# A change to a kernel

A Trainium2 kernel in raw Bass. Each change is traced through the code before it is run; then its result is given, and at the end why.

## The inputs

From the reference program:

~~~python
kernel_name = 'mk_conv_attn_hybrid_d2_conv_nchw128_r4_519542'
~~~

The reference program's inputs, by name, type and shape:

~~~text
x: float32 [8, 32, 16, 16]
L0_conv_offset_w: float32 [18, 32, 3, 3]
L0_conv_offset_b: float32 [18]
L0_conv_weight: float32 [32, 32, 3, 3]
L0_conv_bias: float32 [32]
L1_attn_W_in: float32 [32, 128]
L1_attn_W_delta: float32 [64, 64]
L1_attn_W_B: float32 [64, 64]
L1_attn_W_C: float32 [64, 64]
L1_attn_W_out: float32 [64, 32]
L1_attn_A: float32 [64, 64]
L1_attn_D: float32 [64]
L1_ffn_ffn_w1: float32 [33, 19, 32, 128]
L1_ffn_ffn_b1: float32 [33, 19, 128]
L1_ffn_ffn_w2: float32 [33, 19, 128, 32]
L1_ffn_ffn_b2: float32 [33, 19, 32]
L1_ffn_wq: float32 [33, 19, 32, 32]
L1_ffn_wk: float32 [33, 19, 32, 32]
L1_ffn_wv: float32 [33, 19, 32, 32]
L1_ffn_wo: float32 [33, 19, 32, 32]
L1_ffn_attn_mask: bool [33, 19]
L1_ffn_ffn_mask: bool [33, 19]
~~~

## The kernel

This version passes the check below. Parts that the changes do not touch are left out, as marked.

~~~python
from contextlib import ExitStack
import concourse.bass as bass
from concourse import mybir
B, C, HW = 8, 32, 256
SIDE = 16
PAIRS, HALVES = 4, 2
TAPS = 9
OFFS = 2 * TAPS
DI = 64
LAYERS, OPS, HID = 33, 19, 128
TOK = HALVES * HW
SEQ = PAIRS * HW
# ... lines 13 to 18 stand in the diff
        out[name] = (at, at + size)
# ... lines 20 to 29 stand in the diff
    AX = mybir.AxisListType
    SCALE = 1.0 / C ** 0.5
    ctx = ExitStack()
    with ctx:
        def sb(name, shape, dt=f32):
            return ctx.enter_context(nc.sbuf_tensor(name, shape, dt))
# ... lines 36 to 43 stand in the diff
        row0_picks = sb("row0_picks", [128, GROUPS * 128], bf16)
        zero_bf = sb("zero_bf", [128, BANK], bf16)
        chosen = sb("chosen", [128, 3 * PER - 1])
# ... lines 47 to 63 stand in the diff
        stats = sb("stats", [128, HALVES, 6])
# ... lines 65 to 76 stand in the diff
        xpad = region("conv", HALVES * PADDED * PADDED).rearrange("p (b y x) -> p b y x", b=HALVES, y=PADDED)
        xn = region("conv", TOK)
        off = region("conv", TOK)
        hat = region("conv", 8 * HATS).rearrange("p (i c o y) -> p i c o y", i=8, c=8, o=6)
# ... lines 81 to 98 stand in the diff
        qs, ks, vs, ot, ri_wide, ri_turned = (region("ffn", TOK) for _ in range(6))
        es = [region("ffn", 1024).rearrange("p (c k) -> p c k", c=4) for _ in range(2)]
        pt = [region("ffn", 1024) for _ in range(2)]
        mx = region("ffn", 16)
        nm = region("ffn", 16)
# ... lines 104 to 110 stand in the diff
        stepno = sb("stepno", [1, 2 * LAYERS])
        tab = sb("tab", [1, OPS * 3 * LAYERS])
        cand = sb("cand", [1, 3 * LAYERS])
        best = sb("best", [1, 4])
        cur = sb("cur", [1, 1])
        ctl = sb("ctl", [1, 4], i32)
        first_hid = sb("first_hid", [128, 1])
        ps = ctx.enter_context(nc.psum_tensor("ps", [128, 8 * BANK], f32))
        def bank(i, n=1):
# ... lines 120 to 132 stand in the diff
        gn_var, gn_sd, xn_ready = map(sem, ["gn_var", "gn_sd", "xn_ready"])
        off_done, off_ready, offT_done, hat_diff, hat_ready = map(
            sem, ["off_done", "off_ready", "offT_done", "hat_diff", "hat_ready"])
        z_done, z_ready = map(sem, ["z_done", "z_ready"])
        samp_made = [sem(f"samp_made{j}") for j in range(3)]
        samp_turned, turned_ready, chunk_summed, conv_done = map(
            sem, ["samp_turned", "turned_ready", "chunk_summed", "conv_done"])
        ln_in, ln_cen, ln_sq, ln_var, ln_sd, ln_out = map(
            sem, ["ln_in", "ln_cen", "ln_sq", "ln_var", "ln_sd", "ln_out"])
        ln_inv, ln_turned = sem("ln_inv"), sem("ln_turned")
        delta_done, xs_done, b_done, gate_in_done, c_done = map(
            sem, ["delta_done", "xs_done", "b_done", "gate_in_done", "c_done"])
        xs_ready, gate_ready, row0_picks_ready = sem("xs_ready"), sem("gate_ready"), sem("row0_picks_ready")
        part_rest, bx_ready, c_ready = map(sem, ["part_rest", "bx_ready", "c_ready"])
# ... lines 147 to 154 stand in the diff
        late_scanned, late_prod_ready = sem("late_scanned"), sem("late_prod_ready")
        h_ready, row_done, ctl_step, ctl_words, ctl_ready, ctl_read, held = map(
            sem, ["h_ready", "row_done", "ctl_step", "ctl_words", "ctl_ready", "ctl_read", "held"])
        w_attn_in, w_up_in, w_down_in = sem("w_attn_in"), sem("w_up_in"), sem("w_down_in")
        bd_ready, qkv_done, qv_ready, k_ready, score_done, max_ready, exp_done, probT_done, probT_ready = map(
            sem, ["bd_ready", "qkv_done", "qv_ready", "k_ready", "score_done", "max_ready", "exp_done", "probT_done",
                  "probT_ready"])
        pv_done, ri_wide_ready, ri_turn_done, ri_turned_ready, head_ready, attn_out, attn_step = map(
            sem, ["pv_done", "ri_wide_ready", "ri_turn_done", "ri_turned_ready", "head_ready", "attn_out", "attn_step"])
        relu_table, exp_table = sem("relu_table"), sem("exp_table")
        up_done, act_relu, down_done, step_over = map(sem, ["up_done", "act_relu", "down_done", "step_over"])
        first_up_done, first_relu = sem("first_up_done"), sem("first_relu")
        fin_ready = [sem(f"fin_ready{half}") for half in range(HALVES)]
        out_stored = sem("out_stored")
# ... lines 169 to 179 left out
        def column_half(c):
            return slice(c * BANK, (c + 1) * BANK)
# ... lines 182 to 189 left out
        def store(eng, half):
            eng.dma_start(out[half], fin[:, half * HW:(half + 1) * HW]).then_inc(out_stored, 16)
# ... lines 192 to 196 left out
                eng.reg_mov(r, 0)
            return regs
        @block.sync
# ... lines 200 to 208 stand in the diff
            sp.dma_start(stepno[:, :], steps).then_inc(ctl_in, 16)
            for p, groups in ((0, (0, 1)), (1, (0, 1)), (2, (0, 1)), (0, (2,)), (1, (2,)), (2, (2,)),
                              (0, (3,)), (1, (3,)), (2, (3,))):
                sp.wait_ge(part_ready[p], 2)
                for g in groups:
                    sp.dma_start(stack[32 * p:32 * p + 32, g * SEQ:(g + 1) * SEQ],
                                 pieces[p][32 * g:32 * g + 32, :]).then_inc(stack_in[g], 16)
            regs = control_registers(sp, "sp")
            steps_done, _, _ = counters(sp, "sp")
            layer, op = regs[0], regs[1]
            sp.wait_ge(ctl_ready, 1)
            load_control(sp, regs)
            with sp.While(lambda: sp.snap(layer) < LAYERS):
# ... lines 222 to 224 left out
                at = sp.snap(sp.snap(layer) * OPS + sp.snap(op), min_val=0, max_val=LAYERS * OPS - 1)
                sp.dma_start(wup, w_up[bass.ds(at, 1), :, :].rearrange("o c n -> (o c) n").unsqueeze(0)
                             .broadcast_to([PAIRS, C, HID + 1])).then_inc(w_up_in, 16)
                sp.dma_start(wdn, w_down[bass.ds(at, 1), :, :].rearrange("o c n -> (o c) n")).then_inc(w_down_in, 16)
# ... lines 229 to 232 left out
            sp.wait_ge(fin_ready[0], 1)
            store(sp, 0)
            sp.wait_ge(out_stored, 16 * HALVES)
        @block.gpsimd
        def _(pool_e):
            pool_e.memset(ones[:, :], 1.0).then_inc(table_input, 1)
# ... lines 239 to 245 stand in the diff
                               .broadcast_to([96, HALVES, PER, DI])).then_inc(picks_ready, 1)
            pool_e.wait_ge(const_in, 16)
            onehot = part["onehot"].rearrange("p (b w) -> p b w", b=HALVES)
            pool_e.tensor_copy(chosen[:, 0:2 * PER - 1], onehot[:, 0, :]).then_inc(chosen_ready, 1)
            pool_e.tensor_copy(chosen[:, 2 * PER - 1:], onehot[:, 1, PER - 1:]).then_inc(chosen_ready, 1)
# ... lines 251 to 280 stand in the diff
                act.activation(unused[:, 0:1], ones[:, :], function).then_inc(act_step, 1)
                act.wait_ge(act_step, n)
            act.wait_ge(table_input, 1)
            bring_in(ACT.Sqrt, 1)
            act.wait_ge(eps_set, 1)
            act.wait_ge(gn_var, 2)
            act.activation(gsd[:, :], mv[:, :, 1], ACT.Sqrt, bias=eps[:, :]).then_inc(gn_sd, 1)
            def evacuate_filters(n):
                half, side = divmod(n, 2)
                for two in range(2):
                    act.wait_ge(z_done, 2 * n + two + 1)
                    act.activation(zs[:, half, 2 * two:2 * two + 2, side, :], bank(3 + 2 * two, 2)
                                   .rearrange("p (q k) -> p q k", q=2)[:, :, 0:TAPS * C], ACT.Copy).then_inc(z_ready, 1)
# ... lines 294 to 303 left out
            for it in range(HALVES * ROWS):
                for j in range(3):
                    if it:
                        act.wait_ge(chunk_summed, 3 * (it - 1) + j + 1)
                    for side in range(2):
                        s = 2 * j + side
                        act.wait_ge(samp_turned, 6 * it + s + 1)
                        act.activation(sampT[j][:, 2 * side:2 * side + 2].rearrange("p q h n -> p (q h n)"),
                                       bank(2 + 2 * (s % 3), 2), ACT.Copy).then_inc(turned_ready, 1)
                    if j == 0 and 0 < it < HALVES * ROWS - 1:
                        hats(it + 1)
            def layer_norm(n):
                act.wait_ge(ln_cen, n + 1)
                act.activation(sq[:, :], bank(1), ACT.Square).then_inc(ln_sq, 1)
# ... lines 318 to 326 stand in the diff
            for c in range(2):
# ... lines 328 to 356 stand in the diff
            act.wait_ge(ctl_ready, 1)
            load_control(act, regs)
            with act.While(lambda: act.snap(regs[0]) < LAYERS):
                act.reg_add(steps_done, steps_done, 1)
                with act.If(act.snap(regs[2]) > 0):
                    a = act.snap(attns)
                    at = act.snap(act.snap(regs[0]) * OPS + act.snap(regs[1]), min_val=0, max_val=LAYERS * OPS - 1)
                    act.dma_start(wat, w_attn[bass.ds(at, 1), :, :].rearrange("o c n -> (o c) n").unsqueeze(0)
                                  .broadcast_to([PAIRS, C, 128])).then_inc(w_attn_in, 16)
                    act.activation(unused[:, 1:2], ones[:, :], ACT.Exp).then_inc(exp_table, 1)
                    act.wait_ge(exp_table, a + 1)
                    act.wait_ge(qkv_done, 3 * a + 1)
                    act.activation(qs, bank(0), ACT.Copy).then_inc(qv_ready, 1)
                    act.wait_ge(qkv_done, 3 * a + 3)
                    act.activation(vs, bank(2), ACT.Copy).then_inc(qv_ready, 1)
# ... lines 372 to 401 left out
        def _(dve):
# ... lines 403 to 408 left out
            dve.wait_ge(x_in, 16 * HALVES)
# ... lines 410 to 419 left out
            for half in range(HALVES):
                dve.tensor_scalar(xpad[:, half, 1:1 + SIDE, 1:1 + SIDE],
                                  xq[:, half * HW:(half + 1) * HW].rearrange("p (y x) -> p y x", y=SIDE),
                                  mv[:, half, 0:1], grs[:, half:half + 1], ALU.subtract, ALU.mult)\
                   .then_inc(xn_ready, 1)
            dve.wait_ge(xn_ready, HALVES)
            dve.tensor_copy(xn.rearrange("p (b y x) -> p b y x", b=HALVES, y=SIDE),
# ... lines 427 to 433 stand in the diff
                pos = bank(1)[:, half * HW:(half + 1) * HW].rearrange("p (c o) -> p c o", c=8)[:, :, 6 * kk:6 * kk + 6]
                v = hat[:, i, :, :, :]
                dve.tensor_tensor(v, pos.unsqueeze(3).broadcast_to([128, 8, 6, SIDE]),
                                  part["level"].unsqueeze(1).unsqueeze(1).broadcast_to([128, 8, 6, SIDE]),
# ... lines 438 to 440 left out
                dve.scalar_tensor_tensor(flat, flat, -1.0, flat, ALU.mult, ALU.max).then_inc(hat_abs, 1)
# ... lines 442 to 449 left out
            dve.tensor_scalar(t1[:, :], bank(0), part["conv_b"], None, ALU.add).then_inc(ln_in, 1)
# ... lines 451 to 479 left out
            dve.wait_ge(xs_ready, 1)
            dve.wait_ge(b_done, 2)
            dve.tensor_tensor(bx, xs, bank(0, 2), ALU.mult).then_inc(bx_ready, 1)
# ... lines 483 to 525 stand in the diff
                    step(ins)
            settle()
            layer_norm(1, h).then_inc(h_ready, 1)
# ... lines 529 to 531 left out
            def next_step(n):
# ... lines 533 to 542 left out
                dve.scalar_tensor_tensor(v, stepno[:, 0:LAYERS].unsqueeze(1).broadcast_to([1, 3, LAYERS]), cur[:, 0:1],
                                         tab[:, bass.ds(op * (3 * LAYERS), 3 * LAYERS)]
                                         .rearrange("p (s l) -> p s l", s=3), ALU.is_gt, ALU.mult).then_inc(ctl_step, 1)
# ... lines 546 to 621 left out
        def _(pe):
            def quad(q):
                return slice(C * q, C * q + C)
# ... lines 625 to 630 left out
            def filters(n):
                half, side = divmod(n, 2)
# ... lines 633 to 662 left out
            def turn(it, j):
                pe.wait_ge(samp_made[j], it + 1)
                for side in range(2):
# ... lines 666 to 668 left out
                    for q in range(2):
                        for hh in range(2):
                            for t in range(2):
                                at = q * BANK + hh * HW + t * 128
# ... lines 673 to 691 left out
            pe.matmul(bank(0), zero_bf[:, 0:128], zero_bf[:, :], start=False, stop=True).then_inc(conv_done, 1)
            def layer_norm(n, src):
                pe.wait_ge(ln_in, n + 1)
                pe.matmul(bank(1), part["centre"], src[:, :], start=True, stop=True).then_inc(ln_cen, 1)
# ... lines 696 to 703 left out
                for c in range(4):
                    ins = pe.transpose(bank(2)[:, c * 128:(c + 1) * 128], inv_wide[:, c * 128:(c + 1) * 128], ident)
                ins.then_inc(ln_turned, 1)
            layer_norm(0, t1)
# ... lines 708 to 714 stand in the diff
                    ins = pe.matmul(bank(4, 2)[DI * half:DI * half + DI, q * HW:(q + 1) * HW],
# ... lines 716 to 733 stand in the diff
                        if g == 0:
                            pe.wait_ge(part_ready[p], c + 1)
                        ins = pe.matmul(slot(g)[:, column_half(c)], row0_picks[:, g * 128:(g + 1) * 128],
                                        pieces[p][:, column_half(c)], start=p == 0, stop=p == 2)
# ... lines 738 to 743 stand in the diff
                    pe.wait_ge(c_ready, 1)
                if e >= SLOTS:
                    pe.wait_ge(scanned, e - SLOTS + 1)
# ... lines 747 to 750 left out
                    pe.wait_ge(stack_in[g], 16 * 3)
                for c in range(2):
# ... lines 753 to 792 stand in the diff
            steps_done, attns, ffns = counters(pe, "pe")
            def first_token(n):
                pe.wait_ge(h_ready, n)
                pe.matmul(bank(3)[0:1, 0:32], h[:, 0:1], ident[:, 0:C], start=True, stop=True).then_inc(row_done, 1)
# ... lines 797 to 800 left out
            with pe.While(lambda: pe.snap(regs[0]) < LAYERS):
                pe.reg_add(steps_done, steps_done, 1)
                keep_warm(10)
                with pe.If(pe.snap(regs[2]) > 0):
# ... lines 805 to 808 left out
                    for w in range(2):
                        pe.matmul(bank(w), wbd[:, w, :], h[:, :], start=True, stop=True).then_inc(qkv_done, 1)
# ... lines 811 to 826 left out
                    def turn_probabilities(q):
# ... lines 828 to 830 left out
                        for half in range(HALVES):
                            for kt in range(2):
                                for t in range(2):
                                    at = ((half * 2 + kt) * 2 + t) * 128
# ... lines 835 to 891 left out
def _constants(np):
    level = np.arange(SIDE, dtype=np.float32)
    grid = np.zeros((PAIRS, C, HALVES, SIDE, SIDE), np.float32)
    for k in range(TAPS):
        kh, kw = divmod(k, 3)
        grid[:, 2 * k] = (level - 1 + kh)[:, None]
        grid[:, 2 * k + 1] = (level - 1 + kw)[None, :]
    centre = np.eye(128, dtype=np.float32) - np.kron(np.eye(PAIRS, dtype=np.float32),
                                                     np.full((C, C), 1.0 / C, np.float32))
    pairs = np.kron(np.eye(PAIRS, dtype=np.float32), np.full((C, 1), 1.0 / C, np.float32))
    onehot = np.zeros((HALVES, DI, HALVES, 2 * PER - 1), np.float32)
# ... lines 903 to 910 stand in the diff
        out[:, a:b] = parts[name]
    return out
def kernel(**inputs):
# ... lines 914 to 918 left out
    def quad_rows(a):
        return np.tile(a, (PAIRS, 1))
    def block_diagonal(a, n):
        out = np.zeros((n, a.shape[0], n, a.shape[1]), a.dtype)
        for i in range(n):
            out[i, :, i] = a
        return out.reshape(n * a.shape[0], n * a.shape[1])
# ... lines 926 to 932 stand in the diff
    parts["conv_b"] = quad_rows(g["L0_conv_bias"][:, None])
    ow = np.zeros((TAPS, C, C), np.float32)
# ... lines 935 to 951 stand in the diff
    w_attn = np.concatenate([g[f"L1_ffn_{w}"].reshape(n, C, C) for w in ("wq", "wk", "wv", "wo")], axis=2)
    w_up = np.concatenate([g["L1_ffn_ffn_w1"].reshape(n, C, HID), g["L1_ffn_ffn_b2"].reshape(n, C, 1)], axis=2)
    w_down = np.concatenate([g["L1_ffn_ffn_w2"].reshape(n, HID, C), g["L1_ffn_ffn_b1"].reshape(n, HID, 1)], axis=2)
# ... lines 955 to 962 stand in the diff
    }
    arrays = {k: np.ascontiguousarray(v) for k, v in arrays.items()}
# ... lines 965 to 971 left out
~~~

## The check

Each version is built for the chip and then run in the instruction-level simulator with its race detector on. The run must end, and the outputs must be finite and agree with the reference within bounds. A version can fail by a data race, a semaphore race, a deadlock, NaN or inf, wrong values, a read of memory that it has not written, or a refusal by the build. The simulator fills memory that was never written with NaN and refuses most reads of bytes that still belong to an earlier tile.

## Change 1, to the kernel above

~~~diff
--- before.py
+++ after.py
@@ -13,6 +13,9 @@
 GN_EPS = 1e-5
 BANK = 512
 GROUPS, PER = 4, 16
+BATCH, BATCHES = 14, 4
+LAST = BATCH * BATCHES
+CHUNKS, PLACES, STEP = 4, 16, 8
 def columns(sizes):
     at, out = 0, {}
     for name, size in sizes:
@@ -20,10 +23,12 @@
         at += size
     return out, at
 CONST, CONST_W = columns([("offset_b", 1), ("conv_b", 1), ("level", SIDE), ("ident", 128),
-                          ("centre", 128), ("pairs", PAIRS), ("onehot", HALVES * (2 * PER - 1)), ("grid", TOK)])
-SSM, SSM_W = columns([("w_xs", PAIRS * DI), ("w_delta", 128), ("w_b", 128), ("w_c", 128),
-                      ("w_gate", PAIRS * HALVES * 128), ("w_out", HALVES * C), ("a", DI)])
-def hybrid_kernel(nc, x, const, offset_w, conv_w, ssm_w, spread_w, masks, steps, w_attn, w_up, w_down, out):
+                          ("centre", 128), ("pairs", PAIRS), ("onehot", HALVES * (2 * PER - 1))])
+PROJ, PROJ_W = columns([("w_xs", PAIRS * DI), ("w_delta", 128), ("w_b", 128), ("w_c", 128),
+                        ("w_gate", BATCHES * PAIRS * PLACES)])
+SSM, SSM_W = columns([("w_gate_late", HALVES * 128), ("w_out_late", HALVES * 128),
+                      ("w_out", BATCHES * 2 * 128), ("a", DI)])
+def hybrid_kernel(nc, x, const, grid_rows, offset_w, conv_w, proj_w, ssm_w, spread_w, masks, steps, w_attn, w_up, w_down, out):
     f32, bf16, i32, u32, u8 = (mybir.dt.float32, mybir.dt.bfloat16, mybir.dt.int32, mybir.dt.uint32, mybir.dt.uint8)
     ALU = mybir.AluOpType
     ACT = mybir.ActivationFunctionType
@@ -36,8 +41,6 @@
         def sem(name):
             return ctx.enter_context(nc.semaphore(name))
         cst = sb("cst", [128, CONST_W])
-        offw = sb("offw", [128, TAPS * 128])
-        convw = sb("convw", [128, TAPS * C])
         ssmw = sb("ssmw", [128, SSM_W])
         spread = sb("spread", [96, 32], bf16)
         picks = sb("picks", [96, PER * 128], bf16)
@@ -47,17 +50,10 @@
         part = {n: cst[:, a:b] for n, (a, b) in CONST.items()}
         wt = {n: ssmw[:, a:b] for n, (a, b) in SSM.items()}
         ident = part["ident"]
-        xq = sb("xq", [128, TOK])
         t1 = sb("t1", [128, TOK])
-        t2 = sb("t2", [128, TOK])
-        cen = sb("cen", [128, TOK])
-        sq = sb("sq", [128, TOK])
         root = sb("root", [128, 16])
         inv = sb("inv", [128, 16])
-        inv_wide = sb("inv_wide", [128, TOK])
         tn = sb("tn", [128, TOK])
-        h = sb("h", [128, TOK])
-        fin = sb("fin", [128, TOK])
         unused = sb("unused", [128, 3])
         ones = sb("ones", [128, 1])
         eps = sb("eps", [128, 1])
@@ -65,12 +61,13 @@
         mv = sb("mv", [128, HALVES, 2])
         gsd = sb("gsd", [128, HALVES])
         grs = sb("grs", [128, HALVES])
-        pool = sb("pool", [128, 31 * 1024])
+        POOL = 45312
+        pool = sb("pool", [128, POOL])
         used = {"conv": 0, "ssm": 0, "ffn": 0}
         def region(phase, n):
             a = used[phase]
             used[phase] = a + n
-            assert used[phase] <= 31 * 1024
+            assert used[phase] <= POOL
             return pool[:, a:a + n]
         PADDED = SIDE + 2
         HATS = 8 * 6 * SIDE
@@ -81,18 +78,29 @@
         zs = region("conv", 16 * TAPS * C).rearrange("p (b q h k) -> p b q h k", b=HALVES, q=PAIRS, h=2)
         samp = [region("conv", 8 * HW).rearrange("p (c n) -> p c n", c=8) for _ in range(3)]
         sampT = [region("conv", 8 * HW).rearrange("p (q h n) -> p q h n", q=PAIRS, h=2) for _ in range(3)]
-        xs = region("ssm", SEQ)
+        xq = region("conv", TOK)
+        grid = region("conv", TOK)
+        offw = region("conv", TAPS * 128)
+        convw = region("conv", TAPS * C)
+        proj = region("conv", PROJ_W)
+        wt.update({n: proj[:, a:b] for n, (a, b) in PROJ.items()})
+        RING = 2 * BATCH
+        bx = region("ssm", SEQ)
+        dbx = [region("ssm", SEQ) for _ in range(3)]
+        delta_wide = [region("ssm", SEQ) for _ in range(2)]
+        c_placed = region("ssm", SEQ // STEP * 32)
+        crossed = region("ssm", 2 * SEQ)
         gate = region("ssm", SEQ)
-        bx = region("ssm", SEQ)
+        gate_late = region("ssm", HW)
         cn = region("ssm", SEQ)
-        rest = region("ssm", SEQ)
-        pieces = [region("ssm", SEQ // 2).bitcast(bf16) for _ in range(3)]
         stack = region("ssm", GROUPS * SEQ // 2).bitcast(bf16)
-        dbx = [region("ssm", SEQ) for _ in range(GROUPS)]
-        delta_wide = [region("ssm", SEQ) for _ in range(2)]
-        state = [region("ssm", SEQ) for _ in range(GROUPS)]
-        prod = [region("ssm", SEQ) for _ in range(2 * GROUPS)]
-        gated = region("ssm", SEQ)
+        states = region("ssm", RING * SEQ)
+        state = [states[:, r * SEQ:(r + 1) * SEQ] for r in range(RING)]
+        xs, rest = state[RING - 1], state[RING - 2]
+        pieces = [state[RING - 4 + p // 2][:, (p % 2) * (SEQ // 2):(p % 2 + 1) * (SEQ // 2)].bitcast(bf16)
+                  for p in range(3)]
+        cen, sq, inv_wide, t2, h, fin = (region("ffn", TOK) for _ in range(6))
+        wbd = region("ffn", 4 * 128).rearrange("p (w n) -> p w n", w=4)
         wat = region("ffn", 128)
         wup = region("ffn", HID + 4)[:, 0:HID + 1]
         wdn = region("ffn", C + 4)[:, 0:C + 1]
@@ -104,7 +112,6 @@
         sm = region("ffn", 16)
         ri = region("ffn", 16)
         hid = region("ffn", PAIRS * TOK).rearrange("p (q n) -> p q n", q=PAIRS)
-        wbd = sb("wbd", [128, 4, 128])
         top = sb("top", [1, 8])
         idx = sb("idx", [1, 8], u32)
         mask8 = sb("mask8", [1, 2 * OPS * LAYERS], u8)
@@ -120,13 +127,25 @@
             return ps[:, i * BANK:(i + n) * BANK]
         SLOTS = 3
         def on_pool(e):
-            return e % GROUPS == GROUPS - 1 and e < DI - 1
+            return 2 <= e < DI - 4
         def on_dve_upto(e):
             return sum(not on_pool(i) for i in range(e + 1))
+        def cross_upto(b, i):
+            if b < BATCHES - 1:
+                return min(32 * CHUNKS, 32 * CHUNKS * (i + 1) // 11)
+            return (18, 36, 56, 78, 102, 128)[i]
+        def chunks_done(b, i):
+            before = cross_upto(b, i - 1) if i else 0
+            return [k for k in range(CHUNKS) if before < 32 * (k + 1) <= cross_upto(b, i)]
+        def place_in_batch(e):
+            b, i = divmod(e - BATCH - 2, BATCH)
+            if b >= BATCHES - 1:
+                return BATCHES - 1, e - BATCH * BATCHES - 2
+            return b, i
         def slot(e):
             return bank(2 + 2 * ((e + 2) % SLOTS), 2)
-        x_in, const_in, offw_in, convw_in, ssmw_in, spread_in, ctl_in = map(
-            sem, ["x_in", "const_in", "offw_in", "convw_in", "ssmw_in", "spread_in", "ctl_in"])
+        x_in, const_in, grid_in, offw_in, convw_in, proj_in, ssmw_in, spread_in, ctl_in = map(
+            sem, ["x_in", "const_in", "grid_in", "offw_in", "convw_in", "proj_in", "ssmw_in", "spread_in", "ctl_in"])
         picks_ready, hat_abs, chosen_ready = sem("picks_ready"), sem("hat_abs"), sem("chosen_ready")
         pad_zeroed, zero_set, wbd_zeroed = map(sem, ["pad_zeroed", "zero_set", "wbd_zeroed"])
         dve_step, act_step = map(sem, ["dve_step", "act_step"])
@@ -147,8 +166,11 @@
         part_ready = [sem(f"part_ready{p}") for p in range(3)]
         stack_in = [sem(f"stack_in{g}") for g in range(GROUPS)]
         delta_copied, pool_dbx_ready = sem("delta_copied"), sem("pool_dbx_ready")
-        delta_spread, da_ready, dbx_ready, scanned, prod_ready, prod_summed, y_done = map(
-            sem, ["delta_spread", "da_ready", "dbx_ready", "scanned", "prod_ready", "prod_summed", "y_done"])
+        delta_spread, da_ready, dbx_ready, scanned, prod_ready, y_done = map(
+            sem, ["delta_spread", "da_ready", "dbx_ready", "scanned", "prod_ready", "y_done"])
+        cross_zeroed, c_placed_ready, cross_done, cross_copied, pick_done, batch_gated = map(
+            sem, ["cross_zeroed", "c_placed_ready", "cross_done", "cross_copied", "pick_done", "batch_gated"])
+        late_gate_in, late_gate_ready = sem("late_gate_in"), sem("late_gate_ready")
         gated_ready, mix_done, last_prod_ready, table_input = map(
             sem, ["gated_ready", "mix_done", "last_prod_ready", "table_input"])
         eps_set = sem("eps_set")
@@ -200,9 +222,11 @@
         def _(sp):
             for half in range(HALVES):
                 sp.dma_start(xq[:, half * HW:(half + 1) * HW], x[half]).then_inc(x_in, 16)
-            sp.dma_start(offw[:, :], offset_w).then_inc(offw_in, 16)
+            sp.dma_start(offw, offset_w).then_inc(offw_in, 16)
             sp.dma_start(cst[:, :], const).then_inc(const_in, 16)
-            sp.dma_start(convw[:, :], conv_w).then_inc(convw_in, 16)
+            sp.dma_start(grid, grid_rows).then_inc(grid_in, 16)
+            sp.dma_start(convw, conv_w).then_inc(convw_in, 16)
+            sp.dma_start(proj, proj_w).then_inc(proj_in, 16)
             sp.dma_start(ssmw[:, :], ssm_w).then_inc(ssmw_in, 16)
             sp.dma_start(spread[:, :], spread_w).then_inc(spread_in, 16)
             sp.dma_start(mask8[:, :], masks).then_inc(ctl_in, 16)
@@ -239,7 +263,6 @@
             pool_e.memset(eps[:, :], GN_EPS).then_inc(eps_set, 1)
             pool_e.memset(zero_bf[:, :], 0.0).then_inc(zero_set, 1)
             pool_e.memset(xpad, 0.0).then_inc(pad_zeroed, 1)
-            pool_e.memset(wbd[:, :, :], 0.0).then_inc(wbd_zeroed, 1)
             pool_e.wait_ge(spread_in, 16)
             pool_e.tensor_copy(picks[:, :].rearrange("p (j b d) -> p b j d", j=PER, b=HALVES),
                                spread[:, :].rearrange("p (b j) -> p b j", b=HALVES).unsqueeze(3)
@@ -251,30 +274,39 @@
             pool_e.tensor_copy(row0_picks[:, :].rearrange("p (k d) -> p k d", k=GROUPS * HALVES),
                                ident.rearrange("p (k j) -> p k j", j=PER)[:, :, 0].unsqueeze(2)
                                .broadcast_to([128, GROUPS * HALVES, DI])).then_inc(row0_picks_ready, 1)
+            pool_e.wait_ge(ln_out, 1)
+            pool_e.memset(c_placed, 0.0).then_inc(cross_zeroed, 1)
+            pool_e.memset(crossed, 0.0).then_inc(cross_zeroed, 1)
             pool_e.wait_ge(c_ready, 1)
-            def product(e):
-                j, g = divmod(e, GROUPS)
-                if j >= 2:
-                    pool_e.wait_ge(prod_summed, j - 1)
+            pool_e.wait_ge(cross_zeroed, 2)
+            for half in range(HALVES):
+                rows = slice(DI * half, DI * half + DI)
+                if half:
+                    pool_e.wait_ge(c_placed_ready, 2)
+                for r in range(2):
+                    pool_e.tensor_copy(
+                        c_placed[rows, :].rearrange("p (b r u i) -> p b r u i", r=2, u=4, i=STEP)[:, :, r, 2 * half + r, :],
+                        cn[rows, :].rearrange("p (b r i) -> p b r i", r=2, i=STEP)[:, :, r, :]).then_inc(c_placed_ready, 1)
+            pool_e.wait_ge(c_placed_ready, 4)
+            pool_e.wait_ge(bx_ready, 1)
+            for e in range(DI):
+                if on_pool(e):
+                    n = e - 2
+                    pool_e.wait_ge(delta_copied, n + 1)
+                    if e >= 3:
+                        pool_e.wait_ge(scanned, e - 2)
+                    pool_e.tensor_tensor(dbx[e % 3], bx, delta_wide[n % 2], ALU.mult).then_inc(pool_dbx_ready, 1)
+            for e in range(LAST, DI - 2):
                 pool_e.wait_ge(scanned, e + 1)
-                return prod[GROUPS * (j % 2) + g], state[e % GROUPS]
-            def added(j):
-                e = GROUPS * j + GROUPS - 1
-                pool_e.wait_ge(delta_copied, j + 1)
-                if j:
-                    pool_e.wait_ge(scanned, e - GROUPS + 1)
-                pool_e.tensor_tensor(dbx[e % GROUPS], bx, delta_wide[j % 2], ALU.mult).then_inc(pool_dbx_ready, 1)
-            pool_e.wait_ge(bx_ready, 1)
-            for e in range(DI - 2):
-                j, g = divmod(e, GROUPS)
-                to, of = product(e)
-                pool_e.tensor_tensor(to, of, cn, ALU.mult).then_inc(prod_ready, 1)
-                if g == 0 and j < PER - 1:
-                    added(j)
-            to, of = product(DI - 2)
+                of = state[e % RING]
+                pool_e.tensor_tensor(of, of, cn, ALU.mult).then_inc(prod_ready, 1)
+            pool_e.wait_ge(scanned, DI - 1)
+            of = state[(DI - 2) % RING]
             for c in range(2):
-                pool_e.tensor_tensor(to[:, column_half(c)], of[:, column_half(c)], cn[:, column_half(c)],
+                pool_e.tensor_tensor(of[:, column_half(c)], of[:, column_half(c)], cn[:, column_half(c)],
                                      ALU.mult).then_inc(late_prod_ready, 1)
+            pool_e.wait_ge(mix_done, 1)
+            pool_e.memset(wbd, 0.0).then_inc(wbd_zeroed, 1)
         @block.scalar
         def _(act):
             def bring_in(function, n):
@@ -318,9 +350,11 @@
                 act.wait_ge(ln_var, n + 1)
                 act.activation(root[:, :], bank(2)[:, 0:16], ACT.Sqrt, bias=eps[:, :]).then_inc(ln_sd, 1)
             layer_norm(0)
+            bring_in(ACT.Silu, 2)
             act.wait_ge(xs_done, 1)
             act.activation(xs, bank(4, 2), ACT.Copy).then_inc(xs_ready, 1)
-            bring_in(ACT.Exp, 2)
+            act.wait_ge(gate_in_done, 1)
+            act.activation(gate, bank(6, 2), ACT.Silu).then_inc(gate_ready, 1)
             for c in range(2):
                 act.wait_ge(delta_done, c + 1)
                 act.activation(pieces[0][:, column_half(c)], bank(2 + c), ACT.Copy).then_inc(part_ready[0], 1)
@@ -328,29 +362,41 @@
                 act.wait_ge(part_rest, c + 1)
                 act.activation(pieces[1][:, column_half(c)], rest[:, column_half(c)], ACT.Copy)\
                    .then_inc(part_ready[1], 1)
+            bring_in(ACT.Exp, 3)
             act.wait_ge(c_done, 2)
             act.activation(cn, bank(4, 2), ACT.Copy).then_inc(c_ready, 1)
-            def copy_delta(e):
-                j = e // GROUPS
-                act.wait_ge(delta_spread, e + 1)
-                if j >= 2:
-                    act.wait_ge(pool_dbx_ready, j - 1)
-                act.activation(delta_wide[j % 2], slot(e), ACT.Copy).then_inc(delta_copied, 1)
+            def copy_cross(b, k):
+                pair, side = divmod(k, 2)
+                act.wait_ge(cross_done, CHUNKS * b + k + 1)
+                if b:
+                    act.wait_ge(pick_done, 2 * (b - 1) + pair + 1)
+                to = crossed[:, pair * SEQ:(pair + 1) * SEQ].rearrange("p (s q n) -> p s q n", s=2, q=PAIRS)
+                act.activation(to[:, side, :, 0:BATCH * STEP],
+                               bank(k % 2)[:, 0:PAIRS * BATCH * STEP].rearrange("p (q n) -> p q n", q=PAIRS),
+                               ACT.Copy).then_inc(cross_copied, 1)
+            act.wait_ge(cross_zeroed, 2)
             for e in range(DI):
                 j, g = divmod(e, GROUPS)
-                if e + 1 < DI and on_pool(e + 1):
-                    copy_delta(e + 1)
-                decay = slot(e).rearrange("p (q n) -> p q n", q=PAIRS)
+                act.wait_ge(delta_spread, e + 1)
                 if on_pool(e):
-                    act.wait_ge(delta_copied, j + 1)
+                    n = e - 2
+                    if n >= 2:
+                        act.wait_ge(pool_dbx_ready, n - 1)
+                    act.activation(delta_wide[n % 2], slot(e), ACT.Copy).then_inc(delta_copied, 1)
+                    act.wait_ge(delta_copied, n + 1)
                 else:
                     act.wait_ge(dbx_ready, on_dve_upto(e))
+                decay = slot(e).rearrange("p (q n) -> p q n", q=PAIRS)
                 act.activation(decay[:, :, 1:HW], decay[:, :, 1:HW], ACT.Exp,
                                scale=wt["a"][:, PER * g + j:PER * g + j + 1]).then_inc(da_ready, 1)
                 act.activation(decay[:, :, 0], zero_bf[:, 0:PAIRS], ACT.Copy).then_inc(da_ready, 1)
-            act.wait_ge(gate_in_done, 1)
-            act.activation(gate, slot(DI - 3), ACT.Silu).then_inc(gate_ready, 1)
-            bring_in(ACT.Sqrt, 3)
+                if e >= BATCH + 2:
+                    b, i = place_in_batch(e)
+                    for k in chunks_done(b, i):
+                        copy_cross(b, k)
+            act.wait_ge(late_gate_in, 1)
+            act.activation(gate_late, bank(2)[:, 0:HW], ACT.Silu).then_inc(late_gate_ready, 1)
+            bring_in(ACT.Sqrt, 4)
             layer_norm(1)
             regs = control_registers(act, "act")
             steps_done, attns, ffns = counters(act, "act")
@@ -427,7 +473,8 @@
                             xpad[:, :, 1:1 + SIDE, 1:1 + SIDE]).then_inc(xn_ready, 1)
             dve.wait_ge(off_done, 1)
             dve.wait_ge(const_in, 16)
-            dve.scalar_tensor_tensor(off, bank(2), part["offset_b"], part["grid"], ALU.add, ALU.add)\
+            dve.wait_ge(grid_in, 16)
+            dve.scalar_tensor_tensor(off, bank(2), part["offset_b"], grid, ALU.add, ALU.add)\
                .then_inc(off_ready, 1)
             def distances(i):
                 kk, half = divmod(i, HALVES)
@@ -483,43 +530,48 @@
             dve.wait_ge(bx_ready, 1)
             def added(e):
                 dve.wait_ge(delta_spread, e + 1)
-                if e >= GROUPS:
-                    dve.wait_ge(scanned, e - GROUPS + 1)
-                dve.tensor_tensor(dbx[e % GROUPS], bx, slot(e), ALU.mult).then_inc(dbx_ready, 1)
-            def scan(e):
+                if e >= 3:
+                    dve.wait_ge(scanned, e - 2)
+                dve.tensor_tensor(dbx[e % 3], bx, slot(e), ALU.mult).then_inc(dbx_ready, 1)
+            def may_scan(e):
                 if on_pool(e):
-                    dve.wait_ge(pool_dbx_ready, e // GROUPS + 1)
+                    dve.wait_ge(pool_dbx_ready, e - 1)
                 else:
                     dve.wait_ge(dbx_ready, on_dve_upto(e))
                 dve.wait_ge(da_ready, 2 * e + 2)
-                if e >= GROUPS:
-                    dve.wait_ge(prod_ready, e - GROUPS + 1)
-                dve.tensor_tensor_scan(state[e % GROUPS], slot(e), dbx[e % GROUPS], 0.0, ALU.mult, ALU.add)\
-                   .then_inc(scanned, 1)
+                if e >= RING:
+                    dve.wait_ge(cross_done, CHUNKS * ((e - RING) // BATCH + 1))
+            def gate_batch(b):
+                dve.wait_ge(gate_ready, 1)
+                dve.wait_ge(pick_done, 2 * b + 2)
+                mine = gate[:, 2 * 128 * b:2 * 128 * (b + 1)]
+                dve.tensor_tensor(mine, bank(0)[:, 0:2 * 128], mine, ALU.mult).then_inc(batch_gated, 1)
             added(0)
             for e in range(DI - 1):
                 if not on_pool(e + 1):
                     added(e + 1)
-                scan(e)
-            dve.wait_ge(dbx_ready, on_dve_upto(DI - 1))
-            dve.wait_ge(da_ready, 2 * DI)
-            dve.wait_ge(prod_ready, DI - GROUPS)
+                may_scan(e)
+                dve.tensor_tensor_scan(state[e % RING], slot(e), dbx[e % 3], 0.0, ALU.mult, ALU.add)\
+                   .then_inc(scanned, 1)
+                if e >= BATCH + 12 and (e - 12) % BATCH == 0 and (e - 12) // BATCH <= BATCHES - 1:
+                    gate_batch((e - 12) // BATCH - 1)
+            may_scan(DI - 1)
+            last = state[(DI - 1) % RING]
             for c in range(2):
-                dve.tensor_tensor_scan(state[-1][:, column_half(c)], slot(DI - 1)[:, column_half(c)],
-                                       dbx[-1][:, column_half(c)], 0.0, ALU.mult, ALU.add).then_inc(late_scanned, 1)
+                dve.tensor_tensor_scan(last[:, column_half(c)], slot(DI - 1)[:, column_half(c)],
+                                       dbx[(DI - 1) % 3][:, column_half(c)], 0.0, ALU.mult, ALU.add)\
+                   .then_inc(late_scanned, 1)
                 dve.wait_ge(late_scanned, c + 1)
-                dve.wait_ge(prod_summed, PER - 2)
-                dve.tensor_tensor(prod[-1][:, column_half(c)], state[-1][:, column_half(c)], cn[:, column_half(c)],
+                dve.tensor_tensor(last[:, column_half(c)], last[:, column_half(c)], cn[:, column_half(c)],
                                   ALU.mult).then_inc(last_prod_ready, 1)
-            dve.wait_ge(gate_ready, 1)
-            for c in range(2):
-                dve.wait_ge(y_done, c + 1)
-                dve.tensor_tensor(gated[:, column_half(c)], bank(c), gate[:, column_half(c)], ALU.mult)\
-                   .then_inc(gated_ready, 1)
+            gate_batch(BATCHES - 1)
+            dve.wait_ge(late_gate_ready, 1)
+            dve.wait_ge(y_done, 1)
+            dve.tensor_tensor(gate_late, bank(3)[:, 0:HW], gate_late, ALU.mult).then_inc(gated_ready, 1)
             dve.wait_ge(mix_done, 1)
             for half in range(HALVES):
                 ins = dve.tensor_tensor(t2[:, half * HW:(half + 1) * HW], t1[:, half * HW:(half + 1) * HW],
-                                        bank(2)[:, half * HW:(half + 1) * HW], ALU.add)
+                                        bank(4)[:, half * HW:(half + 1) * HW], ALU.add)
                 if half:
                     ins.then_inc(ln_in, 1)
                 else:
@@ -708,7 +760,7 @@
             def project(at, weights, inc):
                 for c in range(2):
                     pe.matmul(bank(at + c), weights, xs[:, column_half(c)], start=True, stop=True).then_inc(inc, 1)
-            pe.wait_ge(ssmw_in, 16)
+            pe.wait_ge(proj_in, 16)
             pe.wait_ge(ln_out, 1)
             for q in range(PAIRS):
                 for half in range(HALVES):
@@ -716,18 +768,19 @@
                                     wt["w_xs"][:, q * DI:(q + 1) * DI], tn[:, half * HW:(half + 1) * HW],
                                     start=True, stop=True)
             ins.then_inc(xs_done, 1)
-            def gate_input(q):
-                for half in range(HALVES):
-                    at = (HALVES * q + half) * 128
-                    ins = pe.matmul(slot(DI - 3)[:, q * HW:(q + 1) * HW], wt["w_gate"][:, at:at + 128],
-                                    tn[:, half * HW:(half + 1) * HW], start=half == 0, stop=half == 1)
-                return ins
+            tokens = tn[:, :].rearrange("p (h s w r) -> p s w h r", h=HALVES, s=2, w=8)
+            for b in range(BATCHES):
+                for s in range(2):
+                    ins = pe.matmul(bank(6 + b // 2)[DI * s:DI * s + DI, (b % 2) * HW:(b % 2 + 1) * HW],
+                                    wt["w_gate"][:, b * DI:(b + 1) * DI], tokens[:, s], start=True, stop=True)
+            ins.then_inc(gate_in_done, 1)
             pe.wait_ge(xs_ready, 1)
             project(2, wt["w_delta"], delta_done)
             project(0, wt["w_b"], b_done)
             project(4, wt["w_c"], c_done)
             pe.wait_ge(picks_ready, 1)
             pe.wait_ge(row0_picks_ready, 1)
+            pe.wait_ge(ssmw_in, 16)
             def spread_row0(g):
                 for p in range(3):
                     for c in range(2):
@@ -738,6 +791,8 @@
                 ins.then_inc(delta_spread, 1)
             def spread_delta(e):
                 j, g = divmod(e, GROUPS)
+                if e == 0:
+                    pe.wait_ge(gate_ready, 1)
                 if e == 1:
                     pe.wait_ge(part_rest, 2)
                 if e == 2:
@@ -753,40 +808,86 @@
                     ins = pe.matmul(slot(e)[:, column_half(c)], picks[:, j * 128:(j + 1) * 128],
                                     stack[0:96, g * SEQ + c * BANK:g * SEQ + (c + 1) * BANK], start=True, stop=True)
                 ins.then_inc(delta_spread, 1)
-            def add_products(j, c):
-                for g in range(GROUPS):
-                    ins = pe.matmul(bank(c)[quad(g), :], chosen[:, PER - 1 - j:3 * PER - 1 - j],
-                                    prod[GROUPS * (j % 2) + g][:, column_half(c)], start=False, stop=j == PER - 1)
-                return ins
+            in_ring = states.rearrange("p (e q t) -> p e q t", e=RING, q=PAIRS)
+            def cross(b, at):
+                k, rest_at = divmod(at, 32)
+                pair, side = divmod(k, 2)
+                q, rest_at = divmod(rest_at, 8)
+                r, c = divmod(rest_at, 4)
+                if rest_at == 0 and q == 0:
+                    if k == 0 and b:
+                        pe.wait_ge(batch_gated, b)
+                    if CHUNKS * b + k >= 2:
+                        pe.wait_ge(cross_copied, CHUNKS * b + k - 1)
+                t0 = side * 128 + (pair * 4 + c) * 16 + r * STEP
+                first = (b % 2) * BATCH
+                col = (q * HW + t0) // STEP * 32
+                ins = pe.matmul(bank(k % 2)[quad(c), q * BATCH * STEP:(q + 1) * BATCH * STEP],
+                                c_placed[:, col:col + 32], in_ring[:, first:first + BATCH, q, t0:t0 + STEP],
+                                start=r == 0, stop=r == 1)
+                if at % 32 == 31:
+                    ins.then_inc(cross_done, 1)
+            def pick(b, pair):
+                pe.wait_ge(cross_copied, CHUNKS * b + 3 + pair)
+                mine = crossed[:, pair * SEQ:(pair + 1) * SEQ].rearrange("p (m i) -> p m i", i=STEP)
+                for i in range(STEP):
+                    ins = pe.matmul(bank(0)[:, pair * 128:(pair + 1) * 128].rearrange("p (x i) -> p x i", i=STEP)[:, :, i],
+                                    mine[:, :, i], ident.rearrange("p (x i) -> p x i", i=STEP)[:, :, i],
+                                    start=True, stop=True)
+                ins.then_inc(pick_done, 1)
+            def add_late(e, q):
+                n = e - LAST
+                return pe.matmul(bank(3)[quad(q), 0:HW], chosen[:, PER - 1 - n:3 * PER - 1 - n],
+                                 state[e % RING][:, q * HW:(q + 1) * HW], start=False, stop=e == DI - 1)
+            mix = bank(4).rearrange("p (h s w r) -> p s w h r", h=HALVES, s=2, w=8)
+            def mix_batch(b):
+                pe.wait_ge(batch_gated, b + 1)
+                for s in range(2):
+                    at = (2 * b + s) * 128
+                    pe.matmul(mix[:, s], wt["w_out"][:, at:at + 128], gate[:, b * HW:(b + 1) * HW],
+                              start=False, stop=False)
             for e in range(DI):
                 spread_delta(e)
-                j, g = divmod(e, GROUPS)
-                if e == 2:
-                    pe.wait_ge(bx_ready, 1)
-                    for c in range(2):
-                        pe.matmul(bank(c), zero_bf[:, 0:128], zero_bf[:, :], start=True, stop=False)
-                    pe.wait_ge(chosen_ready, 2)
-                if j and g == 3:
-                    pe.wait_ge(prod_ready, GROUPS * j)
-                    add_products(j - 1, 0)
-                if j > 1 and g == 0:
-                    add_products(j - 2, 1).then_inc(prod_summed, 1)
-            add_products(PER - 2, 1).then_inc(prod_summed, 1)
+                if e == BATCH + 2:
+                    pe.wait_ge(c_placed_ready, 4)
+                if e >= BATCH + 2:
+                    b, i = place_in_batch(e)
+                    done = cross_upto(b, i - 1) if i else 0
+                    if i == 0:
+                        pe.wait_ge(scanned, BATCH * (b + 1))
+                    for at in range(done, cross_upto(b, i)):
+                        cross(b, at)
+                    if b < BATCHES - 1 and 11 <= i <= 12:
+                        pick(b, i - 11)
             pe.wait_ge(scanned, DI - 2)
-            for q in range(PAIRS):
-                ins = gate_input(q)
-            ins.then_inc(gate_in_done, 1)
-            pe.wait_ge(prod_ready, DI - 2)
+            for half in range(HALVES):
+                ins = pe.matmul(bank(2)[:, 0:HW], wt["w_gate_late"][:, half * 128:(half + 1) * 128],
+                                tn[:, half * HW:(half + 1) * HW], start=half == 0, stop=half == 1)
+            ins.then_inc(late_gate_in, 1)
+            for pair in range(2):
+                pick(BATCHES - 1, pair)
+            pe.wait_ge(chosen_ready, 2)
+            pe.matmul(bank(3)[:, 0:HW], zero_bf[:, 0:128], zero_bf[:, 0:HW], start=True, stop=False)
+            for e in range(LAST, DI - 2):
+                pe.wait_ge(prod_ready, e - LAST + 1)
+                for q in range(PAIRS):
+                    add_late(e, q)
+            pe.wait_ge(scanned, DI - 1)
+            pe.matmul(bank(4), zero_bf[:, 0:128], zero_bf[:, :], start=True, stop=False)
+            for b in range(BATCHES - 1):
+                mix_batch(b)
             for c in range(2):
                 pe.wait_ge(late_prod_ready, c + 1)
                 pe.wait_ge(last_prod_ready, c + 1)
-                add_products(PER - 1, c).then_inc(y_done, 1)
-            for q in range(PAIRS):
-                pe.wait_ge(gated_ready, q // 2 + 1)
-                for half in range(HALVES):
-                    ins = pe.matmul(bank(2)[quad(q), half * HW:(half + 1) * HW],
-                                    wt["w_out"][:, half * C:(half + 1) * C],
-                                    gated[:, q * HW:(q + 1) * HW], start=True, stop=True)
+                for e in (DI - 2, DI - 1):
+                    for q in (2 * c, 2 * c + 1):
+                        ins = add_late(e, q)
+            ins.then_inc(y_done, 1)
+            mix_batch(BATCHES - 1)
+            pe.wait_ge(gated_ready, 1)
+            for half in range(HALVES):
+                ins = pe.matmul(bank(4)[:, half * HW:(half + 1) * HW], wt["w_out_late"][:, half * 128:(half + 1) * 128],
+                                gate_late, start=False, stop=half == 1)
             ins.then_inc(mix_done, 1)
             layer_norm(1, t2)
             regs = control_registers(pe, "pe")
@@ -903,8 +1004,7 @@
     for half in range(HALVES):
         onehot[half, :, half, PER - 1] = 1.0
     return {"pairs": pairs, "onehot": onehot.reshape(128, -1), "level": np.tile(level, (128, 1)),
-            "ident": np.eye(128, dtype=np.float32), "centre": centre,
-            "grid": grid.reshape(128, TOK)}
+            "ident": np.eye(128, dtype=np.float32), "centre": centre}, grid.reshape(128, TOK)
 def _packed(np, where, width, parts):
     out = np.zeros((128, width), np.float32)
     for name, (a, b) in where.items():
@@ -926,7 +1026,7 @@
     def group_columns(a):
         bd = block_diagonal(a, HALVES).reshape(128, HALVES, GROUPS, PER)
         return bd.transpose(0, 2, 1, 3).reshape(128, 128)
-    parts = _constants(np)
+    parts, grid = _constants(np)
     off_b = np.zeros(C, np.float32)
     off_b[:OFFS] = g["L0_conv_offset_b"]
     parts["offset_b"] = quad_rows(off_b[:, None])
@@ -935,17 +1035,30 @@
     ow[:, :, :OFFS] = g["L0_conv_offset_w"].reshape(OFFS, C, TAPS).transpose(2, 1, 0)
     offset_w = np.concatenate([block_diagonal(w, PAIRS) for w in ow], axis=1)
     conv_w = quad_rows(g["L0_conv_weight"].reshape(C, C, TAPS).transpose(1, 2, 0).reshape(C, TAPS * C))
-    w_out = np.zeros((GROUPS, HALVES, PER, HALVES, C), np.float32)
+    w_in = g["L1_attn_W_in"]
+    channels = [PER * (e % GROUPS) + e // GROUPS for e in range(DI)]
+    w_gate = np.zeros((C, BATCHES, PLACES), np.float32)
+    w_out = np.zeros((BATCHES, 2, 2, PAIRS, PLACES, PAIRS, C), np.float32)
+    for b in range(BATCHES):
+        mine = channels[BATCH * b:BATCH * (b + 1)]
+        w_gate[:, b, :BATCH] = w_in[:, DI:][:, mine]
+        for s in range(2):
+            for q in range(PAIRS):
+                w_out[b, s, s, q, :BATCH, q] = g["L1_attn_W_out"][mine]
+    late = channels[LAST:]
+    w_gate_late = np.zeros((HALVES, PAIRS, C, PAIRS, HALVES, PLACES), np.float32)
+    w_out_late = np.zeros((HALVES, PAIRS, HALVES, PLACES, PAIRS, C), np.float32)
     for half in range(HALVES):
-        w_out[:, half, :, half] = g["L1_attn_W_out"].reshape(GROUPS, PER, C)
-    w_in = g["L1_attn_W_in"]
-    w_gate = np.zeros((C, HALVES, GROUPS, HALVES, PER), np.float32)
-    for half in range(HALVES):
-        w_gate[:, half, :, half] = w_in[:, DI:].reshape(C, GROUPS, PER)
-    ssm = {"w_xs": block_diagonal(w_in[:, :DI], PAIRS), "w_delta": group_columns(g["L1_attn_W_delta"]),
-           "w_b": block_diagonal(g["L1_attn_W_B"], HALVES), "w_c": block_diagonal(g["L1_attn_W_C"], HALVES),
-           "w_gate": block_diagonal(w_gate.reshape(C, -1), PAIRS),
-           "w_out": w_out.reshape(128, HALVES * C), "a": np.tile(g["L1_attn_A"].T, (HALVES, 1))}
+        for q in range(PAIRS):
+            w_gate_late[half, q, :, q, half, :DI - LAST] = w_in[:, DI:][:, late]
+            w_out_late[half, q, half, :DI - LAST, q] = g["L1_attn_W_out"][late]
+    proj = {"w_xs": block_diagonal(w_in[:, :DI], PAIRS), "w_delta": group_columns(g["L1_attn_W_delta"]),
+            "w_b": block_diagonal(g["L1_attn_W_B"], HALVES), "w_c": block_diagonal(g["L1_attn_W_C"], HALVES),
+            "w_gate": np.concatenate([block_diagonal(w_gate[:, b], PAIRS) for b in range(BATCHES)], axis=1)}
+    ssm = {"w_gate_late": w_gate_late.reshape(HALVES, 128, 128).transpose(1, 0, 2).reshape(128, -1),
+           "w_out_late": w_out_late.reshape(HALVES, 128, 128).transpose(1, 0, 2).reshape(128, -1),
+           "w_out": w_out.reshape(BATCHES, 2, 128, 128).transpose(2, 0, 1, 3).reshape(128, -1),
+           "a": np.tile(g["L1_attn_A"].T, (HALVES, 1))}
     steps = np.concatenate([np.arange(LAYERS), LAYERS - np.arange(LAYERS)]).astype(np.float32)[None]
     masks = np.stack([g["L1_ffn_attn_mask"].T, g["L1_ffn_ffn_mask"].T]).reshape(1, -1)
     n = LAYERS * OPS
@@ -955,8 +1068,8 @@
     arrays = {
         "x_dram": g["x"].reshape(B, C, HW),
         "const_dram": _packed(np, CONST, CONST_W, parts),
-        "offset_w_dram": offset_w, "conv_w_dram": conv_w,
-        "ssm_w_dram": _packed(np, SSM, SSM_W, ssm),
+        "grid_dram": grid, "offset_w_dram": offset_w, "conv_w_dram": conv_w,
+        "proj_w_dram": _packed(np, PROJ, PROJ_W, proj), "ssm_w_dram": _packed(np, SSM, SSM_W, ssm),
         "spread_dram": np.tile(np.eye(32, dtype=np.float32), (3, 1)).astype(ml_dtypes.bfloat16),
         "masks_dram": masks, "steps_dram": steps,
         "w_attn_dram": w_attn, "w_up_dram": w_up, "w_down_dram": w_down,
~~~

### Trace

**Step 1. Hunks in order.**
- Constants: BATCH 14, BATCHES 4, LAST 56, CHUNKS 4, PLACES 16, STEP 8. `grid` leaves CONST; weights split into PROJ and SSM.
- Buffers: offw, convw, xq, grid and proj move to "conv"; cen, sq, inv_wide, t2, h, fin and wbd move to "ffn"; POOL becomes 45312; 28 state slots; xs, rest and pieces sit in slots 27 to 24.
- Helpers, semaphores, SP loads.
- Pool: c_placed and crossed memsets, C placement, dbx for e=2..59, late products, wbd memset last.
- ACT: early gate Silu, delta copies, `copy_cross`, late gate.
- DVE: dbx ring of 3, `gate_batch`, late tail.
- PE: gate in banks 6/7, `cross`, `pick`, `add_late`, `mix_batch`.
- Host: grid array and new weight layouts.

**Step 2. Space.** ssm offsets: bx 0, dbx 1024, delta_wide 4096, c_placed 6144, crossed 10240, gate 12288, gate_late 13312, cn 13568, stack 14592, states 16640; 28*1024 more gives 45312, exactly POOL. Conv ends at 28072 and ffn near 13160. Bytes per partition: pool 181248, cst 1360, ssmw 6400, spread 64, picks 4096, row0_picks and zero_bf 2048, chosen 188, t1 and tn 4096, root and inv 128, small statistics 100, top/idx/mask8/stepno 1582, tab 7524, cand 396, the rest 40. The sum is 209270 against about 212992. The remaining 3.7 KB covers rounding of some thirty tensors, so it fits.

**Step 3. Do aliased regions lose live data?** proj at 27176..28072 lies in slots 10 and 11, first written by scan 10; its readers are the projections, which precede spreading. Pieces (slots 24, 25) are read by row-0 matmuls and the stack DMAs; PE waits `stack_in[g], 16 * 3` before using the stack, far ahead of scan 24. xs (slot 27) is read by the projections and bx, and scan 27 follows both. The c_placed memset lands on hat and zs, and waits `ln_out, 1`, downstream of `conv_done`. layer_norm(0) scratch covers xpad and xn, also dead by then. Second use: t2, h, fin and wbd fall on dbx; DVE and Pool wait `mix_done, 1`, behind PE's `scanned, DI - 1` and `y_done` work. Whether omitted code uses xq after convolution cannot be seen.

**Step 4. Who fills the new weights before use?** PE waits `proj_in, 16` before w_xs, w_gate and the projections. ACT's `wt["a"]` needs ssmw: PE waits `ssmw_in, 16` before spreading, and ACT waits `delta_spread`, so the load is ordered. DVE waits `grid_in, 16`. Argument order matches the array dictionary.

**Step 5. Delta slots.** slot(0)=6/7, slot(1)=2/3, slot(2)=4/5. Gate input occupies 6/7, and `if e == 0: pe.wait_ge(gate_ready, 1)` guards it. Slots 1 and 2 have part_rest and c_ready. Later trips wait scanned e-2. Bank 0/1 lost its bx_ready wait, but the first `cross` at e=16 waits scanned 14, after DVE's bx read.

**Step 6. dbx counts.** Pool e=2: n=0, waits delta_copied 1, increments pool_dbx_ready to 1; may_scan(2) waits e-1=1. At e=30, n=28: ACT waits pool_dbx_ready 27, meaning n=26 has left the same delta_wide. Pool waits scanned 28, so e=27 has finished with dbx[0]. Last Pool trip e=59 gives 58, what may_scan(59) waits. DVE owns 0, 1, 60..63; on_dve_upto(63)=6, matching six `added`. ACT overwrites a delta only after its copy or DVE's read.

**Step 7. Ring and first deadlock question.** Batch 0 is slots 0..13. PE e=16 waits scanned 14. Limits are 11, 23, 34, 46, 58, 69, 81, 93, 104, 116, 128, finishing at e=26. Chunk 2 starts at i=5 needing cross_copied 1; chunk 0 completed at i=2. Chunk 3 starts at i=8 needing 2; chunk 1 completed at i=5. Scan 28 waits cross_done 4, issued at PE e=26. Does `gate_batch(0)` at DVE e=26 hang on pick_done 2? The picks are at PE e=27 and 28; spread 28 needs scanned 26, while DVE already has 27 issued. It advances. Batch 1 starts at e=30 with batch_gated 1 available. For batch 2, DVE blocks at e=54 and the picks come at 55 and 56, with the same margin.

**Step 8. Last batch.** place_in_batch(58) is (3,0), and 63 gives i=5. Limits 18, 36, 56, 78, 102, 128; ACT copies chunk 0 at e=59, 1 at 61, 2 at 62, 3 at 63. PE chunk 2 starts at e=61 waiting 13 (chunk 0); chunk 3 starts at e=62 waiting 14 (chunk 1, copied by ACT at e=61). ACT e=61 needs DVE's dbx 61, available after scan 59. No cycle. Scan 56 reuses slot 0 and waits cross_done 12, batch 2 complete; late slots 0..7 miss batch 3's slots 14..27.

**Step 9. Bank 0/1 conflicts.** pick pair 0 writes bank 0 after cross_copied 4b+3, so chunk 2's read is over; chunk 3 sits in bank 1. The next bank 0 cross waits batch_gated b; bank 1 waits all four copies. `copy_cross` waits pick_done before overwriting each crossed pair.

**Step 10. Accumulation bits.** The Trainium skill's PSUM page says a start clears the bank over written quadrants. In `cross`, q is outer, then r, then c: each quadrant sees r=0 start, then r=1 on the same columns before another start there. Correct. Bank 3 and bank 4 are opened by zero matmuls over every used column and 128 partitions, and everything after uses start=False. Bank 4 opens only after scan 62; bank 2/3 after scan 61, slot(61).

**Step 11. Values.** c_placed block u=2*half+r, position i, contains half's C rows; out row is u*8+i, column (e,t). `pick` takes row x*8+i with column m*8+i, x=4c+u, so bank 0 column is w*32+half*16+r*8+i with w=4*pair+c. That is (w h r), the order of `tokens` and `mix`. Row s*64+q*16+place matches w_gate and w_out; places 14 and 15 are memset zeros. Late: n=0..7, chosen puts half 0 at n and half 1 at 16+n, matching w_gate_late and w_out_late. Channel order 16*(e%4)+e//4 agrees with a's column PER*g+j.

**Step 12. Operand legality.** New access patterns have at most three free dimensions; outputs stay within one bank and at most 448 columns. Pool touches only SBUF. ACT and DVE PSUM writes are fp32. The in-place late multiply on DVE follows `late_scanned`; halves are independent because decay is zero at each q start. c_placed copies stay inside each partition, so the Q7 core rule is not met.

**Step 13. Weighing.** No fault was found. The riskiest access is the reuse of ring slots and bank 0 between batches; `dve.wait_ge(cross_done, CHUNKS * ((e - RING) // BATCH + 1))` and `pe.wait_ge(batch_gated, b)` close it. Omitted readers of moved buffers and builder limits on multi-dimensional matmul operands remain as residual risk. The forecast is a pass.

Verdict before the run: it passes the check (chance of passing: 80 in 100).

### Result

The version passed the check.

## Why change 1 passed

A near version failed with a data race:

~~~text
RaceCondition: Serialization hazard (Pool instruction with Q7 core 4 writing SBUF partitions 64-79 then Pool instruction with Q7 core 0 writing SBUF partitions 64-79): the earlier instruction is Pool instruction #14 and engine Pool is only synchronized with Pool instructions through #13 when the current instruction issues; two Q7 cores both reading, or both writing, the same 16 SBUF partitions at the same time can corrupt data and hang the Pool engine (seen on trn2 hardware). Make the Pool engine wait for the earlier instruction's completion before it issues the current one.
Earlier instruction:
[cut]
~~~

From that version to this one:

~~~diff
--- before.py
+++ after.py
@@ -279,11 +279,14 @@
             pool_e.memset(crossed, 0.0).then_inc(cross_zeroed, 1)
             pool_e.wait_ge(c_ready, 1)
-            pool_e.wait_ge(cross_zeroed, 1)
+            pool_e.wait_ge(cross_zeroed, 2)
             for half in range(HALVES):
                 rows = slice(DI * half, DI * half + DI)
+                if half:
+                    pool_e.wait_ge(c_placed_ready, 2)
                 for r in range(2):
                     pool_e.tensor_copy(
                         c_placed[rows, :].rearrange("p (b r u i) -> p b r u i", r=2, u=4, i=STEP)[:, :, r, 2 * half + r, :],
                         cn[rows, :].rearrange("p (b r i) -> p b r i", r=2, i=STEP)[:, :, r, :]).then_inc(c_placed_ready, 1)
+            pool_e.wait_ge(c_placed_ready, 4)
             pool_e.wait_ge(bx_ready, 1)
             for e in range(DI):
@@ -885,5 +888,5 @@
             for half in range(HALVES):
                 ins = pe.matmul(bank(4)[:, half * HW:(half + 1) * HW], wt["w_out_late"][:, half * 128:(half + 1) * 128],
-                                gate_late, start=False, stop=True)
+                                gate_late, start=False, stop=half == 1)
             ins.then_inc(mix_done, 1)
             layer_norm(1, t2)
~~~

The easiest place to break is the Pool C placement. `pool_e.memset(crossed, 0.0)` starts at partition 0, so core 4 writes partitions 64-79. The half 1 copy uses `rows = slice(DI * half, DI * half + DI)`, which starts at 64. Its core 0 therefore writes 64-79. Different bytes do not help: by the message, two Q7 cores must not both read, or both write, the same 16 partitions at once. The GPSIMD page adds that consecutive Pool instructions are no barrier between cores.

The near version waited only `cross_zeroed, 1`, which covers the `c_placed` memset. Its message has core 4 of #14 against a later core 0 on 64-79, with Pool synchronized only through #13. The half 0 copies stop at partition 63, so #14 is likely the `crossed` memset and the later instruction a half 1 copy. `pool_e.wait_ge(cross_zeroed, 2)` closes that pair.

`pool_e.wait_ge(c_placed_ready, 4)` closes the mirror case: core 0 of a half 1 copy on 64-79, then core 4 of the start-0 `dbx` product. That pair without its wait is not run. The wait for 2 separates copies that write disjoint halves; no run tests it alone.

On a chip. No chip run of this version is shown, and a pass in the simulator leaves that open.

The trace in hindsight. The forecast was right, but the core-ownership risk was dismissed on a wrong ground. Step 12 is false: "c_placed copies stay inside each partition, so the Q7 core rule is not met". Cores count from the operand's start, so the half 1 copies put core 0 on partitions 64-79, where core 4 of each memset wrote. The rule applies, and the waits for 2 on `cross_zeroed` and 4 on `c_placed_ready` satisfy it. Step 13 therefore names the ring and bank 0 as riskiest and omits this place.

Step 12's "at most 448 columns" is also false: the new `pe.matmul(bank(4), zero_bf[:, 0:128], zero_bf[:, :], start=True, stop=False)` writes 512, which still fits one bank. These counts hold on recount: 209270 bytes, pool end 45312, the batch limits, and waits 13 and 14. Steps 7 to 9 carried the deadlock and ordering case. The pass settles for the simulator the doubts about left-out readers of moved buffers (step 3) and builder limits on matmul operands.

To carry over. When a change adds Pool instructions with different start partitions, list for each which Q7 core serves each 16 partitions, and require a completion wait or an explicit drain wherever an access and an earlier one, both reading or both writing, give the same 16 partitions to different cores, even on different bytes.
